# A change to a kernel

A Trainium2 kernel in raw Bass. Each change is traced through the code before it is run; then its result is given, and at the end why.

## The inputs

From the reference program:

~~~python
kernel_name = 'mk_decoder_postln_d1_seqx_r4_5c2a32'
~~~

The reference program's inputs, by name, type and shape:

~~~text
x: float32 [16, 112, 256]
ctx_2048: float32 [16, 375, 512]
mask_BxS2_if0: int32 [16, 375]
L0_attn_W_in: float32 [1024, 256]
L0_attn_conv_w: float32 [512, 4]
L0_attn_conv_b: float32 [512]
L0_attn_log_dt: float32 [512]
L0_attn_log_A_real: float32 [512, 8]
L0_attn_A_imag: float32 [512, 8]
L0_attn_C_re: float32 [512, 8]
L0_attn_C_im: float32 [512, 8]
L0_attn_D: float32 [512]
L0_attn_W_out: float32 [256, 512]
L0_xattn_W_in: float32 [256, 256]
L0_xattn_b_in: float32 [256]
L0_xattn_g_res: float32 [256]
L0_xattn_g_init: float32 [512]
L0_ffn_Wr: float32 [8, 256]
L0_ffn_br: float32 [8]
L0_ffn_W1: float32 [8, 1024, 256]
L0_ffn_b1: float32 [8, 1024]
L0_ffn_W2: float32 [8, 256, 1024]
L0_ffn_b2: float32 [8, 256]
~~~

## The kernel

This version passes the check below. Parts that the changes do not touch are left out, as marked.

~~~python
from contextlib import ExitStack
import math
import numpy as np
import concourse.bass as bass
from concourse import mybir
F32 = mybir.dt.float32
BF16 = mybir.dt.bfloat16
I32 = mybir.dt.int32
ALU = mybir.AluOpType
ACT = mybir.ActivationFunctionType
AX_X = mybir.AxisListType.X
NB, L, D = 16, 112, 256
H, MODES, TAPS = 512, 8, 4
C, PATCHES = 512, 375
NE, FF = 8, 1024
T = NB * L
P = 128
HT = H // P
DT = D // P
FT = FF // P
NC = 4
CB = NB // NC
CW = CB * L
NFFT = 2 * L
PT, PP = 3, 125
LO, LA = 16, L // 16
TILES = (T - NE) // P + NE
TPE = -(-T // P)
EPS = 1e-5
LOGP = -0.001
DECAY = -math.log(-math.expm1(LOGP))
BCOEF = math.exp(LOGP)
MAGIC = 1.5 * 2.0 ** 23
TWO_PI_HI = 6.28125
TWO_PI_LO = 2 * math.pi - TWO_PI_HI
PI_BELOW = 3.1415925
PAST = 1.0e4
def constant_columns():
    t = np.arange(L)
    parts = {}
    def put(name, a):
        full = np.zeros((P, a.shape[1]), np.float32)
        full[:a.shape[0]] = a
        parts[name] = full
    put("ident", np.eye(P))
    put("iota", np.tile(np.arange(P), (P, 1)))
    put("part", np.arange(P)[:, None])
    lags = list(LO * np.arange(LA)) + list(range(LO)) + [0.5]
    put("lags", np.tile(np.array(lags), (P, 1)))
# ... lines 50 to 70 left out
    put("seq_m16", np.tile(np.arange(NB) - NB, (P, 1)))
    put("expert_m8", np.tile(np.arange(NE) - NE, (P, NB)))
    not_first = np.ones((NE, NB))
    not_first[:, 0] = 0
    put("seq_reset", np.tile(not_first.ravel(), (P, 1)))
    put("tile_from", np.tile(P * np.arange(TPE), (P, NE)))
    put("tile_no", np.tile(np.arange(TILES).repeat(NE), (P, 1)))
# ... lines 78 to 82 left out
def need(engine, semaphore, value):
    if not (isinstance(value, int) and value <= 0):
        engine.wait_ge(semaphore, value)
def decoder_layer(nc, ins, out):
    at, _ = constant_columns()
    n_const = max(b for _, b in at.values())
    NLAG = LA + LO + 1
    with ExitStack() as ctx:
        def sb(name, shape, dt=F32):
            return ctx.enter_context(nc.sbuf_tensor(name, shape, dt))
        def sem(name):
            return ctx.enter_context(nc.semaphore(name))
        x2_rows = nc.dram_tensor("x2_rows", (T + 1, D), F32, kind="Internal").ap()
        ps = ctx.enter_context(nc.psum_tensor("ps", [P, 8, 512], F32))
        class Region:
            def __init__(self, tensor, words):
                self.tensor, self.words, self.used = tensor, words, 0
            def cut(self, words, rows=P):
                self.used += words
                assert self.used <= self.words, (self.used, self.words)
                return self.tensor[0:rows, self.used - words:self.used]
        consts = sb("consts", [P, n_const])
        n_early = at["eps"][1]
        def const(name, rows=P):
            a, b = at[name]
            return consts[0:rows, a:b]
        ident = const("ident")
        ones16 = sb("ones16", [P, P], BF16)
        tri16 = sb("tri16", [L, L], BF16)
        w_x = sb("w_x", [P, DT, D])
# ... lines 113 to 117 left out
        logits = sb("logits", [L, NB * NE])
        w1_flat = sb("w1", [P, NE * DT * FF])
        w1 = w1_flat[:, :].rearrange("p (e k f) -> p e k f", e=NE, k=DT)
        r = Region(w1_flat, NE * DT * FF)
        nm = HT * NLAG * MODES
        theta = r.cut(2 * nm)
        turns = r.cut(2 * nm)
        mag = r.cut(nm)
        n_prod = LA * LO * 2 * MODES
        k_prods = [w1_flat[:, 0:n_prod], w1_flat[:, n_prod:2 * n_prod], r.cut(n_prod)]
        assert 2 * n_prod <= 5 * nm
        k_tmp = r.cut(HT * LA * MODES).rearrange("p (h a m) -> p h a m", h=HT, a=LA)
        modes_a = r.cut(HT * LA * 2 * MODES).rearrange("p (h a m) -> p h a m", h=HT, a=LA)
        modes_c = r.cut(HT * LO * 2 * MODES).rearrange("p (h c m) -> p h c m", h=HT, c=LO)
        cplx = r.cut(HT * LA * MODES * 2).rearrange("p (s h a m) -> p s h a m", s=2, h=HT, a=LA)
        kern = r.cut(HT * L).rearrange("p (h l) -> p h l", h=HT)
        kern_t = r.cut(H, L)
        log_dt, dt, d_skip = r.cut(HT), r.cut(HT), r.cut(HT)
        ssm = r.cut(4 * HT * MODES).rearrange("p (s m) -> p s m", s=4)
        km = r.cut(24 * HT * MODES).rearrange("p (s m) -> p s m", s=24)
        conv_w = r.cut(HT * TAPS).rearrange("p (h w) -> p h w", h=HT)
        conv_b = r.cut(HT)
        conv_acc = r.cut(2 * CW).rearrange("p (r n) -> p r n", r=2)
        conv_x = r.cut(2 * CW).rearrange("p (r n) -> p r n", r=2)
        lens = r.cut(PATCHES, NB).bitcast(I32)
        ends = r.cut(4 * PATCHES, NB).rearrange("b (s n) -> b s n", s=4)
        ends_t = r.cut(PT * NB, PP)
        far = k_prods[2][0:PP, 0:T]
        pad_row = r.cut(D, 1)
        assert r.used >= 3 * DT * FF
        k_prods.append(r.cut(n_prod))
        fall = k_prods[3][0:L, 0:T]
        dt_count, recip_count, mag_count = [], [], []
        w2_flat = sb("w2", [P, NE * FT * D])
        w2 = w2_flat[:, :].rearrange("p (e m d) -> p e m d", e=NE, m=FT)
        r = Region(w2_flat, NE * FT * D)
        x_time = r.cut(NB * H, L).rearrange("p (b h) -> p b h", b=NB)
        hid_t = r.cut(DT * T).rearrange("p (k t) -> p k t", k=DT)
        w_in = r.cut(DT * 2 * H).rearrange("p (k h) -> p k h", k=DT)
        w_out = r.cut(HT * D).rearrange("p (k d) -> p k d", k=HT)
        spec = r.cut(3 * H, L).rearrange("p (s h) -> p s h", s=3)
        shared = sb("shared", [P, 2048])
        plug = shared[0:L, 0:T]
        decay = shared[0:L + 1, 0:T]
        b2 = shared[:, :].rearrange("p (e d) -> p e d", e=NE)
        N_B = 10176
        stage_b = sb("stage_b", [P, N_B])
        r = Region(stage_b, N_B)
        def two(words, rows=P):
            return r.cut(2 * words, rows).rearrange("p (r n) -> p r n", r=2)
        prod = r.cut(4 * H, L).rearrange("p (s h) -> p s h", s=4)
        y_spec = r.cut(2 * H, L).rearrange("p (s h) -> p s h", s=2)
        z_act, gated = two(HT * L), two(HT * L)
        x_res, x1, x2_sum, x2, ctx_sb = two(D, L), two(D, L), two(D, L), two(D, L), two(C, L)
        late = r.used
        x1_pre = r.cut(D, L)
        x1_t, x2_t = two(DT * L), two(DT * L)
        u = two(D, L + 1)
        decay_b = two(L, L + 1)
        ctx_sq = r.cut(C // 2, L).bitcast(BF16)
        small_b = r.cut(80, L)
        bn = [small_b[:, 0:6], small_b[:, 6:12]]
        mv = [[small_b[:, 12 + 4 * n + 2 * q:14 + 4 * n + 2 * q] for q in range(2)] for n in range(2)]
        nr = [[small_b[:, 20 + 8 * n + 4 * q:24 + 8 * n + 4 * q] for q in range(2)] for n in range(2)]
        cs = [small_b[:, 36 + 4 * q:40 + 4 * q] for q in range(2)]
        rr = [small_b[:, 44 + 4 * q:48 + 4 * q] for q in range(2)]
        r = Region(stage_b, N_B)
        run = stage_b[0:L, late:late + T]
        hits = r.cut(PT * T // 2, PP).bitcast(BF16).rearrange("p (k n) -> p k n", k=PT)
        assert r.used <= 6 * H + 4 * HT * L
        r = Region(stage_b, N_B)
        h_sb = r.cut(FF)
        h_t = two(FF)
        rows_t = two(D)
        y_sum, y_row = two(D), two(D)
        rows = r.cut(4 * D).rearrange("p (r n) -> p r n", r=4)
        rt = r.cut(9 * NB * NE).rearrange("p (s n) -> p s n", s=9)
        one_hot = r.cut(NB * NE // 2, L).bitcast(BF16)
        tile_n = r.cut(NE * TPE)
        per_e = r.cut(4 * NE).rearrange("p (s e) -> p s e", s=4)
        tile_hits = r.cut(TILES * NE)
        tile_e = r.cut(2 * (TILES + 1)).rearrange("p (s n) -> p s n", s=2)
        tile_expert = r.cut(TILES + 1).bitcast(I32)
        slot_f = r.cut(NB, L)
        slot_part, slot_tile = r.cut(NB, L), r.cut(NB, L)
        in_place = r.cut(NB * P // 2, L).bitcast(BF16).rearrange("p (b n) -> p b n", b=NB)
        in_tile = r.cut(NB * TILES, L).rearrange("p (b i) -> p b i", b=NB)
        token_parts = r.cut(NB * TILES, L).bitcast(BF16).rearrange("p (b s i) -> p b s i", b=NB, s=2)
        token_of = r.cut(TILES).bitcast(I32)
        token_f = r.cut(TILES)
        f_bn, f_mv, f_nr = r.cut(6), two(2), two(2)
        f_index = two(1).bitcast(I32)
        g_index = r.cut(4).bitcast(I32).rearrange("p (r n) -> p r n", r=4)
        loaded = {k: sem("loaded_" + k) for k in (
            "consts_early", "consts", "ssm", "w_in_x", "w_in_z", "conv", "w_out", "lens", "small", "b2", "w1", "w2", "pad")}
        hid_loaded = [sem(f"hid_loaded{c}") for c in range(NC)]
        far_set = sem("far_set")
        ones_set, tri_set = sem("ones_set"), sem("tri_set")
        b_step, ends_ps, ends_sb, hits_set, count_ps = (
            sem(s) for s in ("b_step", "ends_ps", "ends_sb", "hits_set", "count_ps"))
        run_set, plug_set, plug_scan, plug_ready, fall_step, decay_set, decay_kept = (
            sem(s) for s in ("run_set", "plug_set", "plug_scan", "plug_ready", "fall_step", "decay_set",
                             "decay_kept"))
        k_exp, k_pool, k_phase, k_recip, k_sin, k_prod_set, k_sum = (
            sem(s) for s in ("k_exp", "k_pool", "k_phase", "k_recip", "k_sin", "k_prod_set", "k_sum"))
        kern_ps, kern_sb, spec_ps, spec_set = (sem(s) for s in ("kern_ps", "kern_sb", "spec_ps", "spec_set"))
        in_ps, acc_set, tap_set, conv_done, act_x, xt_ps, xt_set = (
            sem(s) for s in ("in_ps", "acc_set", "tap_set", "conv_done", "act_x", "xt_ps", "xt_set"))
# ... lines 226 to 250 left out
        PRO, EPI = 6, 4
        F_PRO, F_UNROLL = 4, 4
        F_AHEAD = 3
        def b_steps(engine, step):
            for s in range(PRO):
                step(s // 2, s % 2)
            with engine.Fori(PRO // 2, NB // 2) as pair:
                for q in range(2):
                    step(pair, q)
            for s in range(NB, NB + EPI):
                step(s // 2, s % 2)
        def seq(pair, q, lag):
            par, half = (q - lag) % 2, pair + (q - lag) // 2
            b = 2 * half + par
            if isinstance(b, int) and not 0 <= b < NB:
                return None, par, half
            return b, par, half
        def f_steps(engine, step, finish=None):
# ... lines 269 to 271 left out
            with engine.Fori(1, 1 + groups) as group:
                for q in range(F_UNROLL):
                    step(group, q)
            used = engine.value_load(tile_expert[0:1, TILES:TILES + 1], min_val=TPE, max_val=TILES)
            def last_steps(s):
                def end(tiles):
                    for n in range(s, tiles + 2):
                        step(n // F_UNROLL, n % F_UNROLL, tiles)
                    if finish:
                        finish(tiles)
                if s == TILES:
                    end(TILES)
                    return
                with engine.If(used > s):
                    step(s // F_UNROLL, s % F_UNROLL)
                    last_steps(s + 1)
# ... lines 288 to 290 left out
        def tile_of(group, q, lag, tiles):
            place, g = (q - lag) % F_UNROLL, group + (q - lag) // F_UNROLL
            i = F_UNROLL * g + place
            if isinstance(i, int) and not 0 <= i < tiles:
                return None, place, g
            return i, place, g
        def apart(engine, *waits):
            waits = [(s, v if isinstance(v, int) else engine.snap(v)) for s, v in waits]
            if not all(isinstance(v, int) for _, v in waits):
                engine.wait_ge(loaded["consts"], 16)
            for s, v in waits:
                need(engine, s, v)
        K_PHASE = 7
        block = ctx.enter_context(nc.Block())
        @block.sync
        def _(sp):
            sp.dma_start(lens, ins["lens"]).then_inc(loaded["lens"], 16)
            sp.dma_start(consts[:, 0:n_early], ins["consts"][:, 0:n_early]).then_inc(loaded["consts_early"], 16)
            sp.dma_start(w_in[:, :, 0:H], ins["w_in"][:, :, 0:H]).then_inc(loaded["w_in_x"], 16)
            def load_hid(c):
                sp.dma_start(hid_t[:, :, c * CW:(c + 1) * CW], ins["x_t"][:, :, c * CW:(c + 1) * CW])\
                  .then_inc(hid_loaded[c], 16)
            load_hid(0)
            for dst, name in ((conv_w, "conv_w"), (conv_b, "conv_b"), (d_skip, "d_skip")):
                sp.dma_start(dst, ins[name]).then_inc(loaded["conv"], 16)
            for c in range(1, NC):
                load_hid(c)
            sp.dma_start(consts[:, n_early:], ins["consts"][:, n_early:]).then_inc(loaded["consts"], 16)
# ... lines 319 to 330 left out
            def step(pair, q):
                b, par, half = seq(pair, q, 4)
                if b is not None:
                    sp.wait_ge(x2_set, b + 1)
                    sp.dma_start(x2_rows[bass.ds(b * L, L), :], x2[:, par, :]).then_inc(x2_stored[par], 16)
                b, par, half = seq(pair, q, 1)
                if b is not None:
                    sp.wait_ge(dft_ps, b + 1)
                    sp.dma_start(w2_flat[:, bass.ds(b * H, H)], w2_pieces[:, bass.ds(b * H, H)])\
                      .then_inc(loaded["w2"], 16)
                b, par, half = seq(pair, q, 0)
                if b is None:
                    return
                need(sp, u_set, b - 1)
                sp.dma_start(ctx_sb[:, par, :], ins["ctx"][b, :, :]).then_inc(c_loaded[par], 16)
                need(sp, pre_set, b - 1)
                sp.dma_start(x_res[:, par, :], ins["x"][b, :, :]).then_inc(x_loaded[par], 16)
                if isinstance(b, int) and b == 0:
                    sp.wait_ge(spec_set, HT)
                    sp.wait_ge(xt_ps, HT * NC)
                    sp.wait_ge(loaded["pad"], 16)
                if not isinstance(b, int):
                    sp.wait_ge(decay_set, 1)
                sp.dma_start(w1[:, half, par, :], ins["w1"][:, half, par, :]).then_inc(loaded["w1"], 16)
            b_steps(sp, step)
# ... lines 356 to 362 left out
        def _(pool):
            g = nc.gpsimd
            g.memset(ones16[:, :], 1.0).then_inc(ones_set, 1)
            g.memset(pad_row, 0.0).then_inc(pad_set, 1)
            pool.wait_ge(loaded["consts_early"], 16)
            done = 0
            def link(ins_):
                nonlocal done
                done += 1
                ins_.then_inc(k_pool, 1)
                pool.wait_ge(k_pool, done)
            def mul(o, a, b):
                link(g.tensor_tensor(o, a, b, ALU.mult))
            def add(o, a, b):
                link(g.tensor_tensor(o, a, b, ALU.add))
            def sub(o, a, b):
                link(g.tensor_tensor(o, a, b, ALU.subtract))
            def scale(o, a, m, c=0.0):
                link(g.tensor_scalar(o, a, m, c, ALU.mult, ALU.add))
            a_re, a_im, c_re, c_im = (ssm[:, n, :] for n in range(4))
            K = [km[:, n, :] for n in range(24)]
# ... lines 384 to 411 left out
            pool.wait_ge(far_set, 1)
            g.tensor_scalar(hits[:, 0, :], far, 0.0, None, ALU.is_equal).then_inc(hits_set, 1)
            pool.wait_ge(k_recip, 2)
            mul(em1, th, den)
# ... lines 416 to 458 left out
            for h in range(HT):
                for a in range(LA):
                    last = g.tensor_tensor(
                        k_prods[h][:, a * LO * 2 * MODES:(a + 1) * LO * 2 * MODES].rearrange("p (c m) -> p c m", c=LO),
                        modes_c[:, h], modes_a[:, h, a].unsqueeze(1).to_broadcast([P, LO, 2 * MODES]), ALU.mult)
                last.then_inc(k_prod_set, 1)
            m_half = const("m_half", L)
            def rsqrt(o, a, tmp_, chain, count):
                g.tensor_tensor(tmp_, a, const("eps", a.shape[0]), ALU.add).then_inc(chain, 1)
                pool.wait_ge(chain, count + 1)
                return g.tensor_tensor(o, tmp_, m_half[0:o.shape[0]], ALU.pow)
            pool.wait_ge(loaded["consts"], 16)
            g.tensor_copy(tri16[:, :], const("earlier", L)).then_inc(tri_set, 1)
            def step(pair, q):
                b, par, half = seq(pair, q, 1)
                if b is not None:
                    pool.wait_ge(sq_set, b + 1)
                    need(pool, u_set, b - 1)
                    g.tensor_tensor(cs[par][:, 1:2], cs[par][:, 0:1], const("eps", L), ALU.add).then_inc(cs_step, 1)
                    pool.wait_ge(cs_step, b + 1)
                    g.tensor_tensor(rr[par][:, 0:1], cs[par][:, 1:2], m_half, ALU.pow).then_inc(cs_set, 1)
                b, par, half = seq(pair, q, 0)
                if b is not None:
                    pool.wait_ge(prod_set, b + 1)
                    need(pool, idft_ps, b)
                    g.tensor_tensor(y_spec[:, 0, :], prod[:, 0, :], prod[:, 1, :], ALU.subtract)
                    g.tensor_tensor(y_spec[:, 1, :], prod[:, 2, :], prod[:, 3, :], ALU.add).then_inc(y_set, 1)
                b, par, half = seq(pair, q, 2)
                if b is not None:
                    pool.wait_ge(mv1_set, b + 1)
                    need(pool, x1_set, b - 1)
                    need(pool, sum1_set, b - 1)
                    n_ = nr[0][par]
                    rsqrt(n_[:, 1:2], mv[0][par][:, 1:2], n_[:, 0:1], nr1_step, 5 * b).then_inc(nr1_step, 1)
                    pool.wait_ge(nr1_step, 5 * b + 2)
                    g.tensor_tensor(n_[:, 2:3], mv[0][par][:, 1:2], n_[:, 1:2], ALU.mult).then_inc(nr1_step, 1)
                    pool.wait_ge(nr1_step, 5 * b + 3)
                    g.tensor_tensor(n_[:, 2:3], n_[:, 2:3], n_[:, 1:2], ALU.mult).then_inc(nr1_step, 1)
                    pool.wait_ge(nr1_step, 5 * b + 4)
                    rsqrt(n_[:, 3:4], n_[:, 2:3], n_[:, 0:1], nr1_step, 5 * b + 4).then_inc(r1_set, 1)
                b, par, half = seq(pair, q, 3)
                if b is not None:
                    pool.wait_ge(mv2_set, b + 1)
                    need(pool, x2_set, b - 1)
                    rsqrt(nr[1][par][:, 1:2], mv[1][par][:, 1:2], nr[1][par][:, 0:1], nr2_step, b)\
                        .then_inc(r2_set, 1)
# ... lines 505 to 508 left out
            g.tensor_scalar(token_parts[:, :, 1, :], in_tile, const("part", L), None, ALU.mult)\
# ... lines 510 to 512 left out
            def take_index(i, place):
                g.tensor_copy(g_index[:, place, :], token_of[:, bass.ds(i, 1)]).then_inc(g_index_set, 1)
            def gather(place):
                g.indirect_dma_start(rows[:, place, :], None, x2_rows, bass.IndirectOffsetOnAxis(
                    ap=g_index[:, place, :], axis=0)).then_inc(rows_loaded[place], 16)
# ... lines 518 to 523 left out
            def f_step(group, q, tiles=TILES):
# ... lines 525 to 535 left out
                if i is not None:
                    g.tensor_tensor(f_nr[:, par, 0:1], f_mv[:, par, 1:2], const("eps"), ALU.add).then_inc(fn_step, 1)
                if ahead is not None:
                    gather(a_place)
# ... lines 540 to 548 left out
            def finish(tiles):
                for i in range(tiles + 1, min(tiles + F_AHEAD, TILES)):
                    pool.wait_ge(rows_loaded[i % 4], 16 * (i // 4 + 1))
                for place in range(4):
                    pool.wait_ge(rows_out[place], 16 * len(range(place, tiles, 4)))
            f_steps(pool, f_step, finish)
        @block.scalar
        def _(act):
# ... lines 557 to 566 left out
            def a_step(c, h):
                unit = HT * c + h
                par = h % 2
                act.wait_ge(in_ps, unit + 1)
                need(act, act_x, unit - 1)
                a.activation(conv_acc[:, par, :], ps[:, h, 0:CW], ACT.Copy, scale=conv_w[:, h, TAPS - 1:TAPS])\
                 .then_inc(acc_set, 1)
            def a_silu(unit, h):
                par = h % 2
                act.wait_ge(conv_done, unit + 1)
                need(act, xt_ps, unit - 1)
                a.activation(conv_x[:, par, :], conv_acc[:, par, :], ACT.Silu, bias=conv_b[:, h:h + 1])\
                 .then_inc(act_x, 1)
            def a_move(c, h):
                unit = HT * c + h
                act.wait_ge(xt_ps, unit + 1)
                a.activation(x_time[:, bass.ds(CB * c, CB), h * P:(h + 1) * P],
                             ps[0:L, 4 + h % 2, :].rearrange("p (b h) -> p b h", b=CB), ACT.Copy)\
                 .then_inc(xt_set, 1)
            def a_unit(c, h):
                before = (c, h - 1) if h else (c - 1, HT - 1)
                if not (isinstance(c, int) and before[0] < 0):
                    a_silu(HT * c + h - 1, (h - 1) % HT)
                if not (isinstance(c, int) and (c, h) == (NC - 1, HT - 1)):
                    a_step(*((c, h + 1) if h < HT - 1 else (c + 1, 0)))
                before2 = (c, h - 2) if h >= 2 else (c - 1, h + HT - 2)
                if not (isinstance(c, int) and before2[0] < 0):
                    a_move(*before2)
            act.wait_ge(loaded["conv"], 48)
            a_step(0, 0)
            for h in range(HT):
                a_unit(0, h)
                if h == 0:
                    act.wait_ge(k_phase, K_PHASE)
                    a.activation(theta, theta, ACT.Sin).then_inc(k_sin, 1)
            with act.Fori(1, NC - 1) as c:
                for h in range(HT):
                    a_unit(c, h)
            for h in range(HT):
                a_unit(NC - 1, h)
            a_silu(HT * NC - 1, HT - 1)
            a_move(NC - 1, HT - 2)
            a_move(NC - 1, HT - 1)
            for h in range(HT):
                tile = slice(h * P, (h + 1) * P)
                act.wait_ge(kern_ps, h + 1)
                a.activation(kern_t[:, tile], ps[0:L, 4, tile], ACT.Copy).then_inc(kern_sb, 1)
                act.wait_ge(spec_ps, h + 1)
                a.activation(spec[:, :, tile], ps[0:L, 5:8, tile], ACT.Copy).then_inc(spec_set, 1)
            def step(pair, q):
                b, par, half = seq(pair, q, 1)
                if b is not None:
                    act.wait_ge(c_loaded[par], 16 * (half + 1))
                    need(act, cs_set, b - 1)
                    need(act, sq_set, b)
                    a.activation(ctx_sq, ctx_sb[:, par, :], ACT.Square, scale=C ** -0.5, accum_out=cs[par][:, 0:1])\
                     .then_inc(sq_set, 1)
                b, par, half = seq(pair, q, 2)
                if b is not None:
                    act.wait_ge(decay_set, 1)
                    need(act, cross_ps, b - 1)
                    a.activation(decay_b[:, par, :], decay[:, bass.ds(b * L, L)], ACT.Copy).then_inc(decay_kept, 1)
                b, par, half = seq(pair, q, 0)
                if b is not None:
                    act.wait_ge(z_ps, b + 1)
                    need(act, gate_set, b - 1)
                    a.activation(z_act[:, par, :], ps[:, 2, 0:HT * L], ACT.Silu).then_inc(z_set, 1)
                b, par, half = seq(pair, q, 3)
                if b is not None:
                    act.wait_ge(x1t_ps, b + 1)
                    need(act, cross_ps, b - 1)
                    a.activation(x1_t[:, par, :], ps[:, 5, 0:DT * L], ACT.Copy).then_inc(x1t_set, 1)
                b, par, half = seq(pair, q, 4)
                if b is not None:
                    act.wait_ge(x2t_ps, b + 1)
                    need(act, logit_ps, b - 1)
                    a.activation(x2_t[:, par, :], ps[:, 7, 0:DT * L], ACT.Copy).then_inc(x2t_set, 1)
                if isinstance(pair, int) and (pair, q) == (0, 1):
                    act.wait_ge(plug_ready, 2)
                    a.activation(fall, fall, ACT.Exp, scale=-DECAY).then_inc(fall_step, 1)
            b_steps(act, step)
            def f_step(group, q, tiles=TILES):
# ... lines 649 to 653 left out
                if i is not None:
# ... lines 655 to 657 left out
                    for m in range(FT):
                        last = a.activation(h_t[:, par, m * P:(m + 1) * P],
                                            ps[:, 2 + m // 4, (m % 4) * P:(m % 4 + 1) * P], ACT.Relu,
                                            bias=b1[:, bass.ds(e * FT + m, 1)])
                    last.then_inc(ht_set, 1)
            def move_rows(i, place):
                par = place % 2
                act.wait_ge(rt_ps, i + 1)
                need(act, h_ps, i - 1)
                a.activation(rows_t[:, par, :], ps[:, 6, 0:D], ACT.Copy).then_inc(rt_set, 1)
# ... lines 668 to 671 left out
        def _(dve):
            v = nc.vector
            dve.wait_ge(loaded["lens"], 16)
            v.tensor_copy(ends[:, 0, :], lens).then_inc(b_step, 1)
            v.memset(ends[:, 1, :], 1.0).then_inc(b_step, 1)
            dve.wait_ge(b_step, 2)
            v.tensor_tensor_scan(ends[:, 2, :], ends[:, 1, :], ends[:, 0, :], 0.0, ALU.mult, ALU.add)\
             .then_inc(b_step, 1)
            dve.wait_ge(b_step, 3)
            v.tensor_scalar(ends[:, 2, :], ends[:, 2, :], 1.0, None, ALU.subtract).then_inc(b_step, 1)
            dve.wait_ge(b_step, 4)
            v.tensor_scalar(ends[:, 3, :], ends[:, 2, :], 0.0, float(L), ALU.is_lt, ALU.mult).then_inc(b_step, 1)
            dve.wait_ge(b_step, 5)
            v.tensor_tensor(ends[:, 2, :], ends[:, 2, :], ends[:, 3, :], ALU.add).then_inc(b_step, 1)
            dve.wait_ge(ends_ps, 1)
            v.tensor_copy(ends_t, ps[0:PP, 6, 0:PT * NB]).then_inc(ends_sb, 1)
            dve.wait_ge(loaded["consts_early"], 16)
            dve.wait_ge(k_pool, dt_count[0])
            done = 0
            def phase(ins_):
                nonlocal done
                done += 1
                ins_.then_inc(k_phase, 1)
                dve.wait_ge(k_phase, done)
            phase(v.tensor_tensor(
                theta[:, 0:nm].rearrange("p (h l m) -> p h l m", h=HT, l=NLAG),
                const("lags").unsqueeze(1).unsqueeze(3).to_broadcast([P, HT, NLAG, MODES]),
                km[:, 2, :].rearrange("p (h m) -> p h m", h=HT).unsqueeze(2).to_broadcast([P, HT, NLAG, MODES]),
                ALU.mult))
# ... lines 701 to 704 left out
            phase(v.scalar_tensor_tensor(theta, turns, -TWO_PI_LO, theta, ALU.mult, ALU.add))
            v.tensor_scalar(theta, theta, PI_BELOW, -PI_BELOW, ALU.min, ALU.max).then_inc(k_phase, 1)
            assert done + 1 == K_PHASE
            dve.wait_ge(ends_sb, 1)
            for k in range(1, PT):
                v.tensor_tensor(
                    hits[:, k, :].rearrange("p (b t) -> p b t", b=NB),
                    const("iota", PP)[:, 0:L].unsqueeze(1).to_broadcast([PP, NB, L]),
                    ends_t[:, k * NB:(k + 1) * NB].unsqueeze(2).to_broadcast([PP, NB, L]), ALU.is_equal)\
                 .then_inc(hits_set, 1)
            def a_step(c, h):
                unit = HT * c + h
                par = h % 2
                dve.wait_ge(acc_set, unit + 1)
                acc = conv_acc[:, par, :].rearrange("p (b t) -> p b t", b=CB)
                raw = ps[:, h, 0:CW].rearrange("p (b t) -> p b t", b=CB)
                for back in range(1, TAPS):
                    tap = TAPS - 1 - back
                    ins_ = v.scalar_tensor_tensor(acc[:, :, back:L], raw[:, :, 0:L - back],
                                                  conv_w[:, h, tap:tap + 1], acc[:, :, back:L],
                                                  ALU.mult, ALU.add)
                    if back < TAPS - 1:
                        ins_.then_inc(tap_set, 1)
                        dve.wait_ge(tap_set, (TAPS - 2) * unit + back)
                    else:
                        ins_.then_inc(conv_done, 1)
            dve.wait_ge(loaded["conv"], 48)
            dve.wait_ge(k_pool, recip_count[0])
            v.reciprocal(km[:, 5, :], km[:, 5, :]).then_inc(k_recip, 1)
            v.reciprocal(km[:, 6, :], km[:, 6, :]).then_inc(k_recip, 1)
            for h in range(HT):
                a_step(0, h)
            with dve.Fori(1, NC) as c:
                for h in range(HT):
                    a_step(c, h)
            for h in range(HT):
                dve.wait_ge(k_prod_set, h + 1)
                v.tensor_reduce(kern[:, h, :], k_prods[h].rearrange("p (l m) -> p l m", m=2 * MODES), AX_X, ALU.add)\
                 .then_inc(k_sum, 1)
                dve.wait_ge(k_sum, 2 * h + 1)
                v.tensor_tensor(kern[:, h, 0:1], kern[:, h, 0:1], d_skip[:, h:h + 1], ALU.add).then_inc(k_sum, 1)
                if h == 1:
                    for c in range(NC):
                        dve.wait_ge(count_ps, c + 1)
                        v.tensor_scalar(plug[:, c * CW:(c + 1) * CW], ps[0:L, 4 + c, 0:CW], 1.0, None, ALU.min)\
                         .then_inc(plug_set, 1)
            dve.wait_ge(loaded["consts"], 16)
            def normalize(o, src, m, rs):
                return v.tensor_scalar(o, src, m, rs, ALU.subtract, ALU.mult)
            def step(pair, q):
                if isinstance(pair, int) and (pair, q) == (1, 0):
                    dve.wait_ge(fall_step, 1)
                    v.scalar_tensor_tensor(plug, plug, const("part", L), fall, ALU.is_ge, ALU.mult)\
                     .then_inc(decay_set, 1)
                b, par, half = seq(pair, q, 3)
                if b is not None:
                    dve.wait_ge(r1_set, b + 1)
                    need(dve, x1t_ps, b - 1)
                    need(dve, sum1_set, b - 1)
                    normalize(x1[:, par, :], x1_pre, mv[0][par][:, 0:1], nr[0][par][:, 1:2]).then_inc(x1_set, 1)
                b, par, half = seq(pair, q, 0)
                if b is not None:
                    dve.wait_ge(dft_ps, b + 1)
                    dve.wait_ge(spec_set, HT)
                    need(dve, y_set, b)
                    for n, (x_part, k_part) in enumerate(((0, 0), (1, 1), (0, 1), (1, 2))):
                        last = v.tensor_tensor(prod[:, n, :], ps[0:L, x_part, :], spec[:, k_part, :], ALU.mult)
                    last.then_inc(prod_set, 1)
                b, par, half = seq(pair, q, 4)
                if b is not None:
                    dve.wait_ge(r2_set, b + 1)
                    need(dve, x2t_ps, b - 1)
                    need(dve, x2_stored[par], 16 * half)
                    normalize(x2[:, par, :], x2_sum[:, par, :], mv[1][par][:, 0:1], nr[1][par][:, 1:2])\
                        .then_inc(x2_set, 1)
                b, par, half = seq(pair, q, 2)
                if b is not None:
                    dve.wait_ge(cs_set, b + 1)
# ... lines 783 to 799 left out
                    dve.wait_ge(pre_set, b + 1)
                    v.bn_stats(bn[0], x1_pre).then_inc(bn1_set, 1)
                    apart(dve, (bn1_set, b + 1), (r1_set, b - 1))
                    v.bn_aggr(mv[0][par], bn[0]).then_inc(mv1_set, 1)
                b, par, half = seq(pair, q, 3)
                if b is not None:
                    dve.wait_ge(cross_ps, b + 1)
                    dve.wait_ge(x1_set, b + 1)
                    need(dve, x2_set, b - 1)
                    s2 = x2_sum[:, par, :]
                    v.scalar_tensor_tensor(s2, ps[0:L, 6, 0:D], nr[0][par][:, 3:4], x1[:, par, :],
                                           ALU.mult, ALU.add).then_inc(sum1_set, 1)
                    dve.wait_ge(sum1_set, b + 1)
                    v.tensor_tensor(s2, s2, ps[0:L, 6, D:2 * D], ALU.add).then_inc(sum2_set, 1)
                    dve.wait_ge(sum2_set, b + 1)
                    v.bn_stats(bn[1], s2).then_inc(bn2_set, 1)
                    apart(dve, (bn2_set, b + 1), (r2_set, b - 1))
                    v.bn_aggr(mv[1][par], bn[1]).then_inc(mv2_set, 1)
                b, par, half = seq(pair, q, 4)
                if b is not None:
                    dve.wait_ge(logit_ps, b + 1)
                    v.tensor_tensor(logits[:, bass.ds(b * NE, NE)], ps[0:L, 7, 256:256 + NE], b_r[:, :],
                                    ALU.add).then_inc(logit_set, 1)
                if isinstance(pair, int) and (pair, q) == (0, 0):
                    dve.wait_ge(plug_set, NC)
                    dve.wait_ge(run_set, 2)
                    v.tensor_tensor_scan(plug, run, plug, 0.0, ALU.mult, ALU.add).then_inc(plug_scan, 1)
                    dve.wait_ge(plug_scan, 1)
                    v.tensor_scalar(plug, plug, -1.0, 0.0, ALU.add, ALU.max).then_inc(plug_ready, 1)
                    dve.wait_ge(plug_ready, 1)
                    v.tensor_scalar(fall, plug, const("part", L), 0.0, ALU.subtract, ALU.max).then_inc(plug_ready, 1)
                    dve.wait_ge(loaded["small"], 16 * 9)
                    for k in range(DT):
                        v.tensor_scalar(w_x[:, k, :], w_x[:, k, :], g_res[:, k:k + 1], None, ALU.mult).then_inc(b_step, 1)
                    v.tensor_scalar(g_init[:, :], g_init[:, :], BCOEF, None, ALU.mult).then_inc(b_step, 1)
            b_steps(dve, step)
            done = 0
            def link(ins_):
                nonlocal done
                done += 1
                ins_.then_inc(r_step, 1)
                dve.wait_ge(r_step, done)
            dve.wait_ge(logit_set, NB)
            dve.wait_ge(x2t_set, NB)
            for q in range(2):
                dve.wait_ge(x2_stored[q], 16 * NB // 2)
            be = lambda x, n=L: x[0:n].rearrange("p (b e) -> p b e", b=NB)
            lg = logits[:, :].rearrange("p (b e) -> p b e", b=NB)
            best, key, first = rt[0:L, 0, 0:NB], rt[0:L, 1, :], rt[0:L, 2, 0:NB]
            m8 = const("expert_m8", L)
            link(v.tensor_reduce(best, lg, AX_X, ALU.max))
            link(v.tensor_tensor(be(key), lg, best.unsqueeze(2).to_broadcast([L, NB, NE]), ALU.is_equal))
            link(v.tensor_tensor(key, key, m8, ALU.mult))
            link(v.tensor_reduce(first, be(key), AX_X, ALU.min))
            link(v.tensor_tensor(be(rt[0:L, 3, :]), be(m8), first.unsqueeze(2).to_broadcast([L, NB, NE]),
                                 ALU.is_equal))
            chosen = rt[0:L, 3, :]
            v.tensor_copy(one_hot, chosen).then_inc(one_hot_set, 1)
            dve.wait_ge(rank_ps, 1)
            tot, run_, excl = rt[:, 4, :], rt[:, 5, :], rt[:, 6, :]
            link(v.tensor_copy(tot.rearrange("p (e b) -> p b e", b=NB),
                               ps[:, 1, 0:NB * NE].rearrange("p (b e) -> p b e", b=NB)))
            link(v.tensor_tensor_scan(run_, const("seq_reset"), tot, 0.0, ALU.mult, ALU.add))
            link(v.tensor_tensor(excl, run_, tot, ALU.subtract))
            count = run_.rearrange("p (e b) -> p e b", b=NB)[:, :, NB - 1:NB]
            tn = tile_n.rearrange("p (e j) -> p e j", e=NE)
            link(v.tensor_tensor(tn, count.to_broadcast([P, NE, TPE]),
                                 const("tile_from").rearrange("p (e j) -> p e j", e=NE), ALU.is_gt))
            link(v.tensor_reduce(per_e[:, 0, :], tn, AX_X, ALU.add))
            link(v.memset(per_e[:, 1, :], 1.0))
# ... lines 870 to 880 left out
            v.tensor_tensor(in_tile, slot_tile.unsqueeze(2).to_broadcast([L, NB, TILES]),
                            const("iota", L)[:, 0:TILES].unsqueeze(1).to_broadcast([L, NB, TILES]), ALU.is_equal)\
             .then_inc(in_tile_set, 1)
            link(v.scalar_tensor_tensor(slot_part, slot_tile, -float(P), slot_f, ALU.mult, ALU.add))
            for b in range(NB):
                v.tensor_scalar(in_place[:, b, :], const("iota", L), slot_part[:, b:b + 1], None, ALU.is_equal)\
                 .then_inc(place_set, 1)
            link(v.tensor_tensor(tile_hits.rearrange("p (i e) -> p i e", e=NE),
                                 const("tile_no").rearrange("p (i e) -> p i e", e=NE),
                                 per_e[:, 2, :].unsqueeze(1).to_broadcast([P, TILES, NE]), ALU.is_ge))
            link(v.tensor_reduce(tile_e[:, 0, 0:TILES], tile_hits.rearrange("p (i e) -> p i e", e=NE), AX_X, ALU.add))
            v.tensor_copy(tile_e[:, 1, TILES:TILES + 1], per_e[:, 2, NE - 1:NE])
            link(v.tensor_scalar(tile_e[:, 1, 0:TILES], tile_e[:, 0, 0:TILES], float(NE - 1), None, ALU.min))
            v.tensor_copy(tile_expert, tile_e[:, 1, :]).then_inc(experts_set, 1)
            dve.wait_ge(token_ps, 1)
# ... lines 896 to 931 left out
        def _(pe):
            m = nc.tensor
            pe.wait_ge(loaded["consts_early"], 16)
            pe.wait_ge(b_step, 6)
            for k in range(PT):
                last = m.transpose(ps[0:PP, 6, k * NB:(k + 1) * NB], ends[:, 2, k * PP:(k + 1) * PP],
                                   ident[0:NB, 0:NB])
            last.then_inc(ends_ps, 1)
            def a_in(c, h):
                unit = HT * c + h
                need(pe, conv_done, unit - HT + 1)
                for k in range(DT):
                    last_ = m.matmul(ps[:, h, 0:CW], w_in[:, k, h * P:(h + 1) * P],
                                     hid_t[:, k, bass.ds(c * CW, CW)], start=(k == 0), stop=(k == DT - 1))
                last_.then_inc(in_ps, 1)
            def a_turn(unit, h):
                pe.wait_ge(act_x, unit + 1)
                need(pe, xt_set, unit - 1)
                for b in range(CB):
                    last_ = m.transpose(ps[0:L, 4 + h % 2, b * P:(b + 1) * P],
                                        conv_x[:, h % 2, b * L:(b + 1) * L], ident)
                last_.then_inc(xt_ps, 1)
            def a_unit(c, h):
                a_in(c, h)
                if not (isinstance(c, int) and c == 0 and h < 2):
                    a_turn(HT * c + h - 2, (h - 2) % HT)
            pe.wait_ge(loaded["w_in_x"], 16)
            pe.wait_ge(hid_loaded[0], 16)
            for h in range(HT):
                a_unit(0, h)
            for c in range(1, NC):
                pe.wait_ge(hid_loaded[c], 16)
            with pe.Fori(1, NC) as c:
                for h in range(HT):
                    a_unit(c, h)
            a_turn(HT * NC - 2, HT - 2)
            a_turn(HT * NC - 1, HT - 1)
            pe.wait_ge(xt_set, HT * NC)
            pe.wait_ge(hits_set, PT)
            pe.wait_ge(ones_set, 1)
            for c in range(NC):
                for k in range(PT):
                    last = m.matmul(ps[0:L, 4 + c, 0:CW], ones16[0:PP, 0:L], hits[:, k, c * CW:(c + 1) * CW],
                                    start=(k == 0), stop=(k == PT - 1))
                last.then_inc(count_ps, 1)
            def spectrum_and_z(pair, q):
                b, par, half = seq(pair, q, 0)
                if b is not None:
                    need(pe, prod_set, b)
                    m.matmul(ps[0:L, 0, :], const("f_re", L), x_time[:, b, :], start=True, stop=True)
                    m.matmul(ps[0:L, 1, :], const("f_im", L), x_time[:, b, :], start=True, stop=True)\
                     .then_inc(dft_ps, 1)
                b, par, half = seq(pair, q, 0)
                if b is not None:
                    need(pe, z_set, b)
                    for h in range(HT):
                        for k in range(DT):
                            last_ = m.matmul(ps[:, 2, h * L:(h + 1) * L], w_in[:, k, H + h * P:H + (h + 1) * P],
                                             hid_t[:, k, bass.ds(b * L, L)], start=(k == 0), stop=(k == DT - 1))
                    last_.then_inc(z_ps, 1)
            pe.wait_ge(loaded["w_in_z"], 16)
            pe.wait_ge(loaded["consts"], 16)
            spectrum_and_z(0, 0)
            pe.wait_ge(plug_set, NC)
            for h in range(HT):
                tile = slice(h * P, (h + 1) * P)
                pe.wait_ge(k_sum, 2 * (h + 1))
                m.transpose(ps[0:L, 4, tile], kern[:, h, :], ident).then_inc(kern_ps, 1)
                pe.wait_ge(kern_sb, h + 1)
                need(pe, spec_set, h)
                for s, name in enumerate(("f_re", "f_im0", "f_d")):
                    last = m.matmul(ps[0:L, 5 + s, tile], const(name, L), kern_t[:, tile], start=True, stop=True)
                last.then_inc(spec_ps, 1)
            pe.wait_ge(loaded["w_out"], 16)
            pe.wait_ge(loaded["small"], 16 * 9)
            pe.wait_ge(spec_set, HT)
            def step(pair, q):
                if not (isinstance(pair, int) and (pair, q) == (0, 0)):
                    spectrum_and_z(pair, q)
                b, par, half = seq(pair, q, 1)
                if b is not None:
                    pe.wait_ge(y_set, b + 1)
                    need(pe, gate_set, b)
                    for h in range(HT):
                        for s, name in enumerate(("g_re", "g_im")):
                            last_ = m.matmul(ps[:, 3, h * L:(h + 1) * L], y_spec[:, s, h * P:(h + 1) * P],
                                             const(name, L), start=(s == 0), stop=(s == 1))
                    last_.then_inc(idft_ps, 1)
                b, par, half = seq(pair, q, 3)
                if b is not None:
                    pe.wait_ge(x1_set, b + 1)
                    need(pe, x1t_set, b)
                    for k in range(DT):
                        last_ = m.transpose(ps[:, 5, k * L:(k + 1) * L], x1[:, par, k * P:(k + 1) * P],
                                            ident[0:L, 0:L])
                    last_.then_inc(x1t_ps, 1)
                b, par, half = seq(pair, q, 2)
                if b is not None:
                    pe.wait_ge(gate_set, b + 1)
                    need(pe, pre_set, b)
                    for h in range(HT):
                        last_ = m.matmul(ps[0:L, 4, 0:D], gated[:, par, h * L:(h + 1) * L], w_out[:, h, :],
                                         start=(h == 0), stop=(h == HT - 1))
                    last_.then_inc(out_ps, 1)
                b, par, half = seq(pair, q, 4)
                if b is not None:
                    pe.wait_ge(x2_set, b + 1)
                    need(pe, x2t_set, b)
                    need(pe, logit_set, b)
                    for k in range(DT):
                        last_ = m.transpose(ps[:, 7, k * L:(k + 1) * L], x2[:, par, k * P:(k + 1) * P],
                                            ident[0:L, 0:L])
                    last_.then_inc(x2t_ps, 1)
                b, par, half = seq(pair, q, 3)
                if b is not None:
                    pe.wait_ge(x1t_set, b + 1)
                    pe.wait_ge(b_step, 6 + DT + 1)
                    need(pe, sum2_set, b)
                    for k in range(DT):
                        m.matmul(ps[0:L, 6, 0:D], x1_t[:, par, k * L:(k + 1) * L], w_x[:, k, :],
                                 start=(k == 0), stop=(k == DT - 1))
                    pe.wait_ge(u_set, b + 1)
                    pe.wait_ge(decay_kept, b + 1)
                    m.matmul(ps[0:L, 6, D:2 * D], decay_b[:, par, :], u[:, par, :], start=True, stop=True)\
                     .then_inc(cross_ps, 1)
                b, par, half = seq(pair, q, 4)
                if b is not None:
                    pe.wait_ge(x2t_set, b + 1)
                    for k in range(DT):
                        last_ = m.matmul(ps[0:L, 7, 256:256 + NE], x2_t[:, par, k * L:(k + 1) * L], w_r[:, k, :],
                                         start=(k == 0), stop=(k == DT - 1))
                    last_.then_inc(logit_ps, 1)
# ... lines 1064 to 1066 left out
            m.matmul(ps[0:L, 0, 0:NB * NE], tri16[:, :], one_hot, start=True, stop=True)
            m.matmul(ps[:, 1, 0:NB * NE], ones16[0:L, :], one_hot, start=True, stop=True).then_inc(rank_ps, 1)
            pe.wait_ge(parts_set, 1)
            for b in range(NB):
                pe.wait_ge(place_set, b + 1)
                last = m.matmul(ps[:, 2, 0:2 * TILES], in_place[:, b, :],
                                token_parts[:, b, :, :].rearrange("p s i -> p (s i)"), start=(b == 0),
                                stop=(b == NB - 1))
            last.then_inc(token_ps, 1)
            def turn_rows(i, place, gr):
                pe.wait_ge(rows_loaded[place], 16 * (gr + 1))
                need(pe, rt_set, i)
                for k in range(DT):
                    last_ = m.transpose(ps[:, 6, k * P:(k + 1) * P], rows[:, place, k * P:(k + 1) * P], ident)
                last_.then_inc(rt_ps, 1)
# ... lines 1082 to 1119 left out
def kernel(**inputs):
# ... lines 1121 to 1125 left out
    def rows(x, tiles):
        return x.reshape(tiles, P, *x.shape[1:]).swapaxes(0, 1)
    _, table = constant_columns()
    laid = {
        "consts": table,
        "lens": a["mask_BxS2_if0"],
        "x": a["x"],
        "x_t": rows(a["x"].reshape(T, D).T, DT),
# ... lines 1134 to 1148 left out
        "b_r": a["ffn_br"].reshape(1, NE),
        "w1": a["ffn_W1"].transpose(0, 2, 1).reshape(NE, DT, P, FF).transpose(2, 0, 1, 3),
        "b1": a["ffn_b1"].reshape(NE, FT, P).transpose(2, 0, 1).reshape(P, NE * FT),
        "w2": a["ffn_W2"].transpose(0, 2, 1).reshape(NE, FT, P, D).transpose(2, 0, 1, 3),
# ... lines 1153 to 1156 left out
    for name, x in laid.items():
        x = _np.ascontiguousarray(x)
        arrays[f"in_{name}"] = x
        ins[name] = nc.dram_tensor(f"in_{name}", x.shape, _mybir.dt.from_np(x.dtype), kind="ExternalInput").ap()
    out = nc.dram_tensor("out_0", (T, D), F32, kind="ExternalOutput").ap()
# ... lines 1162 to 1165 left out
~~~

## The check

Each version is built for the chip and then run in the instruction-level simulator with its race detector on. The run must end, and the outputs must be finite and agree with the reference within bounds. A version can fail by a data race, a semaphore race, a deadlock, NaN or inf, wrong values, a read of memory that it has not written, or a refusal by the build. The simulator fills memory that was never written with NaN and refuses most reads of bytes that still belong to an earlier tile. The race detector takes semaphore waits and drains, with what follows from them, as order. Queue order serves between TensorE's matmuls and transposes, except in the row-tile case below; on another engine it does not order a compute instruction's write after an earlier compute instruction's read, whatever the distance. It also counts as data races, when nothing orders them, two engines on one PSUM bank and 32-partition quadrant, reads included; two matmuls from different row tiles of one tiling mode into one bank and quadrant; and two Pool instructions in which different Q7 cores both read or both write the same 16 partitions, the cores being counted from each operand's start partition. A wait on an engine's compute instruction covers its earlier compute instructions. Most reads of SBUF or PSUM bytes last written under another tensor's name are refused, padding included.

## Change 1, to the kernel above

~~~diff
--- before.py
+++ after.py
@@ -139,8 +139,12 @@
         conv_b = r.cut(HT)
         conv_acc = r.cut(2 * CW).rearrange("p (r n) -> p r n", r=2)
         conv_x = r.cut(2 * CW).rearrange("p (r n) -> p r n", r=2)
-        lens = r.cut(PATCHES, NB).bitcast(I32)
-        ends = r.cut(4 * PATCHES, NB).rearrange("b (s n) -> b s n", s=4)
+        n_hits = PT * T // 2
+        hits_at = r.used
+        hits = r.cut(n_hits, PP).bitcast(BF16).rearrange("p (k n) -> p k n", k=PT)
+        lens = w1_flat[0:NB, hits_at:hits_at + PATCHES].bitcast(I32)
+        ends = w1_flat[0:NB, hits_at + PATCHES:hits_at + 5 * PATCHES].rearrange("b (s n) -> b s n", s=4)
+        assert 5 * PATCHES <= n_hits and hits_at >= 3 * DT * FF
         ends_t = r.cut(PT * NB, PP)
         far = k_prods[2][0:PP, 0:T]
         pad_row = r.cut(D, 1)
@@ -183,8 +187,6 @@
         rr = [small_b[:, 44 + 4 * q:48 + 4 * q] for q in range(2)]
         r = Region(stage_b, N_B)
         run = stage_b[0:L, late:late + T]
-        hits = r.cut(PT * T // 2, PP).bitcast(BF16).rearrange("p (k n) -> p k n", k=PT)
-        assert r.used <= 6 * H + 4 * HT * L
         r = Region(stage_b, N_B)
         h_sb = r.cut(FF)
         h_t = two(FF)
@@ -743,19 +745,10 @@
                  .then_inc(k_sum, 1)
                 dve.wait_ge(k_sum, 2 * h + 1)
                 v.tensor_tensor(kern[:, h, 0:1], kern[:, h, 0:1], d_skip[:, h:h + 1], ALU.add).then_inc(k_sum, 1)
-                if h == 1:
-                    for c in range(NC):
-                        dve.wait_ge(count_ps, c + 1)
-                        v.tensor_scalar(plug[:, c * CW:(c + 1) * CW], ps[0:L, 4 + c, 0:CW], 1.0, None, ALU.min)\
-                         .then_inc(plug_set, 1)
             dve.wait_ge(loaded["consts"], 16)
             def normalize(o, src, m, rs):
                 return v.tensor_scalar(o, src, m, rs, ALU.subtract, ALU.mult)
             def step(pair, q):
-                if isinstance(pair, int) and (pair, q) == (1, 0):
-                    dve.wait_ge(fall_step, 1)
-                    v.scalar_tensor_tensor(plug, plug, const("part", L), fall, ALU.is_ge, ALU.mult)\
-                     .then_inc(decay_set, 1)
                 b, par, half = seq(pair, q, 3)
                 if b is not None:
                     dve.wait_ge(r1_set, b + 1)
@@ -821,6 +814,11 @@
                     v.tensor_tensor(logits[:, bass.ds(b * NE, NE)], ps[0:L, 7, 256:256 + NE], b_r[:, :],
                                     ALU.add).then_inc(logit_set, 1)
                 if isinstance(pair, int) and (pair, q) == (0, 0):
+                    for c in range(NC):
+                        dve.wait_ge(count_ps, c + 1)
+                        v.tensor_scalar(plug[:, c * CW:(c + 1) * CW], ps[0:L, 4 + c, 0:CW], 1.0, None, ALU.min)\
+                         .then_inc(plug_set, 1)
+                if isinstance(pair, int) and (pair, q) == (0, 1):
                     dve.wait_ge(plug_set, NC)
                     dve.wait_ge(run_set, 2)
                     v.tensor_tensor_scan(plug, run, plug, 0.0, ALU.mult, ALU.add).then_inc(plug_scan, 1)
@@ -832,6 +830,10 @@
                     for k in range(DT):
                         v.tensor_scalar(w_x[:, k, :], w_x[:, k, :], g_res[:, k:k + 1], None, ALU.mult).then_inc(b_step, 1)
                     v.tensor_scalar(g_init[:, :], g_init[:, :], BCOEF, None, ALU.mult).then_inc(b_step, 1)
+                if isinstance(pair, int) and (pair, q) == (1, 0):
+                    dve.wait_ge(fall_step, 1)
+                    v.scalar_tensor_tensor(plug, plug, const("part", L), fall, ALU.is_ge, ALU.mult)\
+                     .then_inc(decay_set, 1)
             b_steps(dve, step)
             done = 0
             def link(ins_):
@@ -967,13 +969,6 @@
             a_turn(HT * NC - 2, HT - 2)
             a_turn(HT * NC - 1, HT - 1)
             pe.wait_ge(xt_set, HT * NC)
-            pe.wait_ge(hits_set, PT)
-            pe.wait_ge(ones_set, 1)
-            for c in range(NC):
-                for k in range(PT):
-                    last = m.matmul(ps[0:L, 4 + c, 0:CW], ones16[0:PP, 0:L], hits[:, k, c * CW:(c + 1) * CW],
-                                    start=(k == 0), stop=(k == PT - 1))
-                last.then_inc(count_ps, 1)
             def spectrum_and_z(pair, q):
                 b, par, half = seq(pair, q, 0)
                 if b is not None:
@@ -992,7 +987,6 @@
             pe.wait_ge(loaded["w_in_z"], 16)
             pe.wait_ge(loaded["consts"], 16)
             spectrum_and_z(0, 0)
-            pe.wait_ge(plug_set, NC)
             for h in range(HT):
                 tile = slice(h * P, (h + 1) * P)
                 pe.wait_ge(k_sum, 2 * (h + 1))
@@ -1002,9 +996,16 @@
                 for s, name in enumerate(("f_re", "f_im0", "f_d")):
                     last = m.matmul(ps[0:L, 5 + s, tile], const(name, L), kern_t[:, tile], start=True, stop=True)
                 last.then_inc(spec_ps, 1)
+            pe.wait_ge(spec_set, HT)
+            pe.wait_ge(hits_set, PT)
+            pe.wait_ge(ones_set, 1)
+            for c in range(NC):
+                for k in range(PT):
+                    last = m.matmul(ps[0:L, 4 + c, 0:CW], ones16[0:PP, 0:L], hits[:, k, c * CW:(c + 1) * CW],
+                                    start=(k == 0), stop=(k == PT - 1))
+                last.then_inc(count_ps, 1)
             pe.wait_ge(loaded["w_out"], 16)
             pe.wait_ge(loaded["small"], 16 * 9)
-            pe.wait_ge(spec_set, HT)
             def step(pair, q):
                 if not (isinstance(pair, int) and (pair, q) == (0, 0)):
                     spectrum_and_z(pair, q)
~~~

### Trace

1. The diff, hunk by hunk.
   - Hunk 1: `hits` is now cut from `w1_flat`, and `lens` and `ends` become views on the same bytes in rows 0:16.
   - Hunk 2: the old `hits` in `stage_b` goes, with its assert.
   - Hunk 3: the DVE clip of the counts into `plug` leaves the `k_sum` loop, and the decay product leaves the head of step (1,0).
   - Hunk 4: the clip is now at the end of DVE step (0,0). The scan, `fall`, `w_x` and `g_init` block moves from (0,0) to (0,1).
   - Hunk 5: the decay product is now at the end of step (1,0).
   - Hunks 6 to 8: the PE count matmuls (banks 4 to 7) move behind the kernel spectrum. The `plug_set` wait goes, and `spec_set >= HT` moves up.

2. Space in `w1_flat`, which has 8·2·1024 = 16384 words. nm = 4·24·8 = 768 and n_prod = 1792.
   - theta, turns and mag end at 3840; k_prods[2] 5632; k_tmp 5856; modes_a 6304; modes_c 7328; cplx 7776; kern 8224; kern_t 8736.
   - The three small ones end at 8748; ssm 8876; km 9644; conv_w and conv_b 9664; conv_acc 10560; conv_x 11456.
   - So `hits_at` = 11456. `hits` takes 3·1792/2 = 2688 words and ends at 14144; ends_t 14192; pad_row 14448; k_prods[3] 16240.
   - This fits. The asserts read 1875 <= 2688 and 11456 >= 6144, and both hold. As bf16, 5376 elements split into 3 by 1792.

3. Do the `hits` writes destroy `lens` or `ends` too early? Relative to `hits_at`, lens is 0..375 and ends rows 0 to 3 are 375..1875. hits[0] is 0..896, hits[1] 896..1792 and hits[2] 1792..2688.
   - DVE writes hits[1] and hits[2] after `dve.wait_ge(ends_ps, 1)` and `dve.wait_ge(ends_sb, 1)`.
   - PE reads `ends[:, 2, ...]` after `b_step` 6, and `ends_ps` comes from its last transpose. That chain covers the last DVE access to `ends`.
   - Pool writes hits[0] after `pool.wait_ge(far_set, 1)`. The lines that set `far` are left out. The printed hits for k = 1, 2 compare iota with `ends_t`, and `far` is the k = 0 counterpart, a value that exists only after `ends_sb`. `ends_sb` follows every read of `lens` and `ends`.
   - All these views carry the one name w1, and every word of `hits` on rows 0:125 is written before PE reads it behind `hits_set >= PT`.

4. Do w1 loads overwrite `hits` before the later count matmuls read it? Load b writes words 1024b to 1024b+1023.
   - Prologue loads 0 to 5 reach 6143, below 11456.
   - b = 11, 12 and 13 touch `hits`. From b = 6 the index is a register value, so `sp.wait_ge(decay_set, 1)` applies. `decay_set` follows `fall_step`, `plug_ready`, `plug_set` and `count_ps`, hence the matmuls.
   - `fall` (14448..16239) is read by the decay product itself, before b = 14. Both are ordered.

5. Is `fall` written over live k_prods[3]? DVE reduces k_prods[3] in the h = 3 trip and waits `k_sum` 7. The write of `fall` is in step (0,1), so it is ordered.

6. PSUM banks 4 to 7 in the new PE order.
   - The kernel transpose into bank 4 follows `xt_set` 16. The spectra use banks 5 to 7.
   - DVE's old read of bank 6 into `ends_t` is before its `k_sum` increments, which PE waits for.
   - The counts follow `spec_set >= 4`, so the ACT reads of banks 4 to 7 are complete. DVE reads bank 4+c only after `count_ps` c+1, while PE is in a later bank.

7. What now holds PE's next write into bank 4 behind the clip, with the `plug_set` wait gone? That write is out, lag 2, b = 0, after `pe.wait_ge(gate_set, b + 1)`.
   - The gate lines are left out. The gate needs `idft_ps`, which PE gives in its step 1, and stands among the DVE lines for later stages; a gate for b = 0 falls in DVE step 1 or 2.
   - The clip ends DVE step 0, and a wait on a DVE instruction covers its earlier ones, so `gate_set` 1 covers the clip.
   - Bank 5 waits `x1_set` (step 3), bank 6 `x1t_set`, bank 7 `x2_set`. All are later still.

8. Does the `run` scan in step (0,1) meet a new writer? `late` = 7936, so run is 7936..9727 of rows 0:112.
   - It overlaps x1_pre, x1_t, x2_t, u and the start of decay_b (9600..9823). `ctx_sq`, written by ACT in step 1, starts at 9824 and is clear.
   - x1_pre and u belong to DVE lag 2, step 2, after `plug_scan` 1 was waited for. decay_b waits `decay_set`. x1_t and x2_t are lags 3 and 4.
   - The SP loads of x_res and ctx_sb end at 7936. This is clear.

9. Deadlock, first steps.
   - DVE step 0: products need `dft_ps` 1 (given before the kernel spectrum) and `spec_set` 4. The clip needs `count_ps` 1 to 4, which need only `spec_set`, `hits_set` and `ones_set`.
   - Step 1: DVE products need `dft_ps` 2 and `y_set` 1; PE needs `prod_set` 1, set before the clip. The scan then runs and `plug_ready` reaches 2. ACT needs `z_ps` 2, then does `fall`.
   - Step 2: ACT stops at `decay_set` before z of b = 2. DVE must reach its end without `z_set` 3. Products b = 2 need `dft_ps` 3, whose matmuls wait `prod_set` 2, and `y_set` 2, which needs `idft_ps` 1.
   - The lag 2 part for b = 0 needs `cs_set` 1 and the out matmul behind `gate_set` 1. A gate for b = 1 needs `z_set` 2, from ACT step 1, and `idft_ps` 2. PE's z for b = 2 needs `z_set` 2 only.
   - DVE therefore gets to `fall_step` and sets `decay_set`, and ACT goes on. Middle steps need `decay_set` >= 1 only, which stays met, and the last steps are unchanged.

10. Chain on `plug`. The clip is followed by `plug_set` 4, the scan by `plug_scan` 1, the next write by `plug_ready` 1, `fall` by `plug_ready` 2 through ACT and `fall_step`, then the in-place product. Every read after write has a wait.

11. `w_x` and `g_init` are scaled one step later. PE reads `w_x` at lag 3 behind `b_step` 6+2+1 = 9, still the right total. The reader of `g_init` is left out. If it is in the lag 2 part, its first trip is step 2, after (0,1). The old waits on `fall_step` never covered `g_init`, so the moved product takes no order away from it.

12. The vacated `stage_b` words (prod, y_spec) lose an alias only. The clip writes `shared`, whose last reader is ACT's decay copy, so the later `b2` load keeps the same end point.

13. Weighing. No fault appears in the printed lines. The riskiest new access is `hits` in w1 bytes that loads 11 to 13 reuse, closed by `sp.wait_ge(decay_set, 1)`. Next is bank 4 without the `plug_set` wait, closed by `gate_set`. What remains uncertain lies in the unprinted gate, `far` and `g_init` lines. The forecast is a pass.

Verdict before the run: it passes the check (chance of passing: 88 in 100).

### Result

The version passed the check.

## Why change 1 passed

A near version failed with a data race:

~~~text
RaceCondition: Single-core race (core 0)
READ(stage_b) without proper synchronization with prior op WRITE(stage_b) which is DVE instruction #75, but this READ is only synchronized with DVE instructions through #74.
Prior Instruction I-2538 : DVE TensorTensor wait:S[spec_set]>=4 out=[dt.float32@stage_b_set:[[10176, 112], [1, 512]]] in=[dt.float32@ps_set:[[4096, 112], [1, 512]], dt.float32@w2_set+14848:[[16384, 112], [1, 512]]] op=AluOpType.mult 
[cut]
~~~

From that version to this one:

~~~diff
--- before.py
+++ after.py
@@ -140,6 +140,10 @@
         conv_acc = r.cut(2 * CW).rearrange("p (r n) -> p r n", r=2)
         conv_x = r.cut(2 * CW).rearrange("p (r n) -> p r n", r=2)
-        lens = r.cut(PATCHES, NB).bitcast(I32)
-        ends = r.cut(4 * PATCHES, NB).rearrange("b (s n) -> b s n", s=4)
+        n_hits = PT * T // 2
+        hits_at = r.used
+        hits = r.cut(n_hits, PP).bitcast(BF16).rearrange("p (k n) -> p k n", k=PT)
+        lens = w1_flat[0:NB, hits_at:hits_at + PATCHES].bitcast(I32)
+        ends = w1_flat[0:NB, hits_at + PATCHES:hits_at + 5 * PATCHES].rearrange("b (s n) -> b s n", s=4)
+        assert 5 * PATCHES <= n_hits and hits_at >= 3 * DT * FF
         ends_t = r.cut(PT * NB, PP)
         far = k_prods[2][0:PP, 0:T]
@@ -184,6 +188,4 @@
         r = Region(stage_b, N_B)
         run = stage_b[0:L, late:late + T]
-        hits = r.cut(PT * T // 2, PP).bitcast(BF16).rearrange("p (k n) -> p k n", k=PT)
-        assert r.used <= 6 * H + 4 * HT * L
         r = Region(stage_b, N_B)
         h_sb = r.cut(FF)
~~~

The place that could most easily have broken is where `hits` lives once the count matmuls run late. They now stand behind `pe.wait_ge(spec_set, HT)`, and DVE's first products wait for the same semaphore plus `dft_ps`, which PE gives before those matmuls. Nothing orders the two.

In the near version `hits` was cut at word 0 of `stage_b` and filled 2688 words, over all of `prod` (0..2047) and part of `y_spec`. Its message names that DVE write: `wait:S[spec_set]>=4`, output at the start of `stage_b`, 512 words by 112 rows, which is `prod[:, 0, :]`. The reader is cut from the message. It is likely a PE count matmul on `hits`. Before the change the counts preceded `spectrum_and_z(0, 0)`, so `dft_ps` covered them.

The passing version keeps the late order and cuts `hits = r.cut(n_hits, PP)` from `w1_flat`, words 11456..14143. Loads 11 to 13 reach those words only behind `sp.wait_ge(decay_set, 1)`, and that wait follows `count_ps`. `lens` and `ends`, under `hits`, are dead once `ends_sb` is given.

The rule comes from the check's text and the message: a read and a write of the same bytes on two engines need a wait between them.

On a chip. No chip run of this version is shown, and a pass in the simulator leaves that open.

The trace in hindsight. Steps 3 and 4 decide it: they close the new bytes of `hits` against `lens`, `ends` and the w1 loads. Step 12 says `prod` and `y_spec` "lose an alias only". This is true, but it does not say that the alias would have raced under the late counts.

Step 6 has a slip: "while PE is in a later bank" fails for c = 3. Bank 7 has none after it, and PE goes on to banks 0 to 3 in step (0,1). The closure stands.

Steps 3, 7, 11 and 12 leaned on left-out lines (`far`, the gate, `g_init`, the `b2` load), and step 9 on the gate too. The pass settles those doubts for the simulator.

To carry over. When matmuls are moved later in a queue, check every alias of their operand's buffer against the writers that the old position held back, here DVE's `prod` writes behind `dft_ps`.
